# A change to a kernel

A Trainium2 kernel in Tile. Each change is traced through the code before it is run; then its result is given, and at the end why.

## The inputs

The reference program's inputs, by name, type and shape:

~~~text
x: float32 [64, 32, 256]
ctx_1024: float32 [64, 257, 256]
L0_xattn_Wq: float32 [256, 256]
L0_xattn_bq: float32 [256]
L0_xattn_Wk: float32 [256, 256]
L0_xattn_bk: float32 [256]
L0_xattn_Wv: float32 [256, 256]
L0_xattn_bv: float32 [256]
L0_xattn_Wo: float32 [256, 256]
L0_xattn_bo: float32 [256]
L0_attn_Wqkv: float32 [256, 768]
L0_attn_bqkv: float32 [768]
L0_attn_Wout: float32 [256, 256]
L0_attn_bout: float32 [256]
L0_attn_Wgate: float32 [256, 256]
L0_attn_bgate: float32 [256]
L0_attn_pos_bias: float32 [40, 16]
L0_ffn_w_gate: float32 [768, 256]
L0_ffn_w_up: float32 [768, 256]
L0_ffn_w_down: float32 [256, 768]
L1_xattn_Wq: float32 [256, 256]
L1_xattn_bq: float32 [256]
L1_xattn_Wk: float32 [256, 256]
L1_xattn_bk: float32 [256]
L1_xattn_Wv: float32 [256, 256]
L1_xattn_bv: float32 [256]
L1_xattn_Wo: float32 [256, 256]
L1_xattn_bo: float32 [256]
L1_attn_Wqkv: float32 [256, 768]
L1_attn_bqkv: float32 [768]
L1_attn_W1p: float32 [256, 64]
L1_attn_W2p: float32 [256, 64]
L1_attn_plucker_scale: float32 [16]
L1_attn_Wout: float32 [256, 256]
L1_attn_bout: float32 [256]
L1_ffn_w1_w: float32 [1024, 256]
L1_ffn_w1_s: float32 [1024]
L1_ffn_w2_w: float32 [1024, 256]
L1_ffn_w2_s: float32 [1024]
L1_ffn_h1_w: float32 [1024, 1024]
L1_ffn_h1_s: float32 [1024]
L1_ffn_h2_w: float32 [1024, 1024]
L1_ffn_h2_s: float32 [1024]
L1_ffn_w3_w: float32 [256, 1024]
L1_ffn_w3_s: float32 [256]
~~~

## The kernel

This version passes the check below.

~~~python
from contextlib import ExitStack
import numpy as np
import concourse.bass as bass
import concourse.tile as tile
from concourse import bass_isa, mybir
from concourse._compat import with_exitstack
from concourse.masks import make_identity
F32 = mybir.dt.float32
F32R = mybir.dt.float32r
I32 = mybir.dt.int32
AF = mybir.ActivationFunctionType
ALU = mybir.AluOpType
AX = mybir.AxisListType
PSUM = bass.MemoryType.PSUM
B, L, D, S = 64, 32, 256, 257
H, HD = 16, 16
NT = B * L
P = 128
NTILE = NT // P
NST = NTILE // 4
ST = 4 * P
SK = S - 1
F0 = 768
F1 = 1024
NEG = -1.0e30
MAGIC = 12582912.0
QMAX = 32767.0
EPS = 1e-5
_COLS = {}
_n = 0
for _name, _w in (
    ("x0_bq", 2), ("x0_bk", 2), ("a0_bq", 2), ("a0_bk", 2), ("a0_bg", 2),
    ("x1_bq", 2), ("x1_bk", 2), ("a1_bq", 2), ("a1_bk", 2), ("plk", 1),
    ("w1_s", 8), ("w2_s", 8), ("h1_s", 8), ("h2_s", 8),
):
    _COLS[_name] = (_n, _n + _w)
    _n += _w
NCOL = _n
_ROWS = {n: i for i, n in enumerate(
    ("x0_bv", "x0_bo", "a0_bv", "a0_bo", "x1_bv", "x1_bo", "a1_bv", "a1_bo", "w3_s"))}
NROW = len(_ROWS)
F1_W = (("f1_w1", 2, F1), ("f1_w2", 2, F1), ("f1_h1", 8, F1), ("f1_h2", 8, F1), ("f1_w3", 8, D))
M_H8, M_H16, M_CAUSAL, M_BATCH, M_J = 0, 8, 24, 56, 60
NMASK = M_J + 96
def bc(ap, axis, n):
    a = ap.unsqueeze(axis)
    shape = list(a.shape)
    shape[axis] = n
    return a.to_broadcast(shape)
@with_exitstack
def tile_perceiver(ctx: ExitStack, tc: tile.TileContext, d: dict, out: bass.AP):
    nc = tc.nc
    const = ctx.enter_context(tc.tile_pool(name="const", bufs=1))
    small = ctx.enter_context(tc.tile_pool(name="small", bufs=3))
    ps = {}
    def psum_plan(stack, **bufs):
        ps.clear()
        for tag, n in bufs.items():
            ps[tag] = stack.enter_context(tc.tile_pool(name=f"ps_{tag}", bufs=n, space=PSUM))
    def bank(tag):
        tag = tag if tag in ps else "mm"
        return ps[tag].tile([P, 512], F32, tag=tag, name=tag)
    def mm_bank(i):
        return bank("mm") if i % 2 == 0 or "sc" not in ps else bank("sc")
    x = const.tile([P, NTILE, D], F32, tag="x", name="x")
    x_view = d["x"].rearrange("(t p) e -> p t e", p=P)
    for st in range(NST):
        nc.sync.dma_start(x[:, 4 * st : 4 * st + 4, :], x_view[:, 4 * st : 4 * st + 4, :])
    cols = const.tile([P, NCOL], F32, tag="cols", name="cols")
    nc.scalar.dma_start(cols, d["cols"])
    masks = const.tile([P, NMASK], F32, tag="masks", name="masks")
    nc.scalar.dma_start(masks, d["masks"])
    w3_s = const.tile([P, D], F32, tag="w3_s", name="w3_s")
    nc.scalar.dma_start(
        w3_s, d["rows"][_ROWS["w3_s"] * D : (_ROWS["w3_s"] + 1) * D].partition_broadcast(P)
    )
    upto_f1 = ExitStack()
    rowp = upto_f1.enter_context(tc.tile_pool(name="rowp", bufs=1))
    rows = rowp.tile([P, NROW, D], F32, tag="rows", name="rows")
    nc.scalar.dma_start(
        rows.rearrange("p r e -> p (r e)"), d["rows"].partition_broadcast(P)
    )
    posb = rowp.tile([P, H, L], F32, tag="posb", name="posb")
    nc.scalar.dma_start(posb.rearrange("p h s -> p (h s)"), d["posb"])
    ident = const.tile([P, P], F32, tag="ident", name="ident")
    make_identity(nc, ident)
    eps = const.tile([P, 1], F32, tag="eps", name="eps")
    nc.gpsimd.memset(eps, EPS)
    def col(name, i=0):
        a = _COLS[name][0] + i
        return cols[:, a : a + 1]
    def row(name):
        return rows[:, _ROWS[name], :]
    h8 = masks[:, M_H8 : M_H8 + 8]
    h16 = masks[:96, M_H16 : M_H16 + 16]
    causal = masks[:, M_CAUSAL : M_CAUSAL + L]
    bmask = masks[:, M_BATCH : M_BATCH + 4]
    jmat = masks[:96, M_J : M_J + 96]
    posb2 = rowp.tile([P, 2, 2, 2, 4, L], F32, tag="posb2", name="posb2")
    posr = posb.rearrange("p (m r h) s -> p m r h s", m=2, r=2)
    for i2 in range(2):
        for m in range(2):
            for r in range(2):
                nc.vector.tensor_tensor(posb2[:, r, i2, m], posr[:, m, r], bc(causal, 1, 4), ALU.add)
    posb2 = posb2.rearrange("p r i m h s -> p (r i m h) s")
    mask0 = bc(causal, 1, 32)
    h4 = const.tile([P, 4], F32, tag="h4", name="h4")
    nc.vector.tensor_tensor(h4, h8[:, 0:4], h8[:, 4:8], ALU.add)
    bias_of_head = {}
    for _b in ("x0_bk", "a0_bk", "a1_bk"):
        bh = const.tile([P, 2, 4], F32, tag=f"bh_{_b}", name=f"bh_{_b}")
        c0 = _COLS[_b][0]
        nc.vector.tensor_tensor(bh, bc(cols[:, c0 : c0 + 2], 2, 4), bc(h4, 1, 2), ALU.mult)
        bias_of_head[_b] = bh
    half_bg = const.tile([P, 2], F32, tag="half_bg", name="half_bg")
    a = _COLS["a0_bg"][0]
    nc.vector.tensor_scalar(half_bg, cols[:, a : a + 2], 0.5, None, ALU.mult)
    def load_w(pool, name, n, kt=2):
        w = pool.tile([P, kt, n], F32, tag=name, name=name)
        nc.sync.dma_start(w, d[name].rearrange("(k p) n -> p k n", p=P))
        return w
    def ln_stats(t0, n, tag):
        st6 = small.tile([P, n, 6], F32, tag=f"st6{tag}", name="st6", bufs=1)
        mv = small.tile([P, n, 2], F32, tag=f"mv{tag}", name="mv", bufs=2)
        for i in range(n):
            nc.vector.bn_stats(st6[:, i, :], x[:, t0 + i, :])
            nc.vector.bn_aggr(mv[:, i, :], st6[:, i, :])
        std = small.tile([P, n], F32, tag=f"std{tag}", name="std", bufs=1)
        nc.scalar.activation(std, mv[:, :, 1], AF.Sqrt, bias=eps)
        rstd = small.tile([P, n], F32, tag=f"rstd{tag}", name="rstd", bufs=2)
        nc.vector.reciprocal(rstd, std)
        return mv, rstd
    def ln_transposed(pool, t0, stats, i0, dst):
        mv, rstd = stats
        xns = []
        for i in range(4):
            xn = pool.tile([P, D], F32, tag="xn", name="xn", bufs=3)
            nc.vector.tensor_scalar(
                xn, x[:, t0 + i, :], mv[:, i0 + i, 0:1], rstd[:, i0 + i : i0 + i + 1],
                ALU.subtract, ALU.mult,
            )
            xns.append(xn)
        for k in range(2):
            pt = bank("tr" if "tr" in ps else "mm")
            for i in range(4):
                nc.tensor.transpose(
                    pt[:, i * P : (i + 1) * P], xns[i][:, k * P : (k + 1) * P], ident
                )
            nc.scalar.copy(dst[:, k, :], pt)
    def proj_T(w, c0, src, i):
        pm = mm_bank(i)
        for k in range(2):
            nc.tensor.matmul(
                pm, lhsT=w[:, k, c0 : c0 + P], rhs=src[:, k, :], start=(k == 0), stop=(k == 1)
            )
        return pm
    def proj_qk(pool, w, c0, src, bias, tag):
        o = pool.tile([P, 2, ST], F32, tag=tag, name=tag, bufs=2)
        for m in range(2):
            pm = proj_T(w, c0 + m * P, src, m)
            nc.scalar.activation(o[:, m, :], pm, AF.Identity, bias=col(bias, m))
        return o
    def proj_k_spread(pool, w, c0, src, bias):
        kb = pool.tile([P, 2, 16, 4, L], F32, tag="kb", name="kb", bufs=2)
        bh = bias_of_head[bias]
        for m in range(2):
            pm = proj_T(w, c0 + m * P, src, 0)
            for h in range(4):
                nc.scalar.activation(
                    kb[:, m, :, h, :],
                    pm.rearrange("p (b l) -> p b l", l=L),
                    AF.Identity,
                    bias=bh[:, m, h : h + 1],
                    scale=h4[:, h : h + 1],
                )
        return kb
    def row2(pool, name):
        r2 = pool.tile([P, 2, D], F32, tag="row2", name="row2", bufs=1)
        nc.gpsimd.tensor_copy(r2, bc(row(name), 1, 2))
        return r2
    def proj_v(w, c0, src, r2, vz):
        for p2 in range(2):
            pm = bank("mm")
            for i2 in range(2):
                i = 2 * p2 + i2
                for k in range(2):
                    nc.tensor.matmul(
                        pm[:, i2 * D : (i2 + 1) * D],
                        lhsT=src[:, k, i * P : (i + 1) * P],
                        rhs=w[:, k, c0 : c0 + D],
                        start=(k == 0), stop=(k == 1),
                    )
            nc.vector.tensor_tensor(
                vz[:, 2 * p2 : 2 * p2 + 2].rearrange("p i q c e -> p (i q) c e")[:, :, 0:3:2, :],
                pm.rearrange("p (q c e) -> p q c e", c=2, e=HD),
                r2.rearrange("p i (q c e) -> p (i q) c e", c=2, e=HD),
                ALU.add,
            )
    def pair_scores(qT, kb, ip, extra=None):
        sc = ps["sc2"].tile([P, 2, 512], F32, tag="sc2", name="sc2")
        for i2 in range(2):
            i = 2 * ip + i2
            c0 = i2 * 256
            if extra is not None:
                lT, jbs = extra
                jb = jbs[i2].rearrange("p b (m r h) s -> p b r m (h s)", m=2, r=2)
                for b in range(4):
                    at = i * P + b * L
                    for r in range(2):
                        nc.tensor.matmul(
                            sc[b * L : (b + 1) * L, r, c0 : c0 + 256],
                            lhsT=lT[:, at : at + L],
                            rhs=jb[:, b, r],
                            start=True, stop=False,
                        )
            for m in range(2):
                for b in range(4):
                    at = i * P + b * L
                    for r in range(2):
                        rs = slice(64 * r, 64 * r + 64)
                        nc.tensor.matmul(
                            sc[b * L : (b + 1) * L, r, c0 + m * P : c0 + (m + 1) * P],
                            lhsT=qT[rs, m, at : at + L],
                            rhs=kb[rs, m, 4 * i + b].rearrange("p h s -> p (h s)"),
                            start=extra is None, stop=extra is None or m == 1,
                        )
        return sc
    def pair_weights(pool, sc, mask):
        sm = pool.tile([P, 32, L], F32, tag="sm", name="sm", bufs=2)
        nc.vector.tensor_tensor(
            sm, sc.rearrange("p r (x s) -> p (r x) s", s=L), mask, ALU.add
        )
        mx = small.tile([P, 32], F32, tag="mx", name="mx")
        nc.vector.tensor_reduce(mx, sm, AX.X, ALU.max)
        nc.vector.tensor_tensor(sm, sm, bc(mx, 2, L), ALU.subtract)
        pe = sm
        nc.scalar.activation(pe, sm, AF.Exp)
        yield
        sums = small.tile([P, 32], F32, tag="sums", name="sums")
        nc.vector.tensor_reduce(sums, pe, AX.X, ALU.add)
        rec = small.tile([P, 32], F32, tag="rec2", name="rec2")
        nc.vector.reciprocal(rec, sums)
        nc.vector.tensor_tensor(pe, pe, bc(rec, 2, L), ALU.mult)
        pt = pool.tile([P, 32, L], F32, tag="pt", name="pt", bufs=1)
        nc.vector.transpose(
            pt.rearrange("p x l -> p (x l)"), pe.rearrange("p x l -> p (x l)")
        )
        pb = pool.tile([P, 32, 4, L], F32, tag="pb", name="pb", bufs=2)
        for b in range(4):
            nc.scalar.activation(pb[:, :, b, :], pt, AF.Copy, scale=bmask[:, b : b + 1])
        return pb
    def pair_out(pool, t, ip, pb, vz, w, gate=None):
        po = bank("o")
        for i2 in range(2):
            for m in range(2):
                for h2 in range(2):
                    for j in range(4):
                        h8 = 2 * j + h2
                        nc.tensor.matmul(
                            po[32 * j : 32 * j + 32, i2 * 256 + m * P : i2 * 256 + (m + 1) * P],
                            lhsT=vz[:, 2 * ip + i2, 4 * m + j, h2 : h2 + 2, :].rearrange(
                                "p c e -> p (c e)"
                            ),
                            rhs=pb[:, (h8 // 4) * 16 + i2 * 8 + m * 4 + h8 % 4].rearrange(
                                "p b l -> p (b l)"
                            ),
                            start=(h2 == 0), stop=(h2 == 1),
                        )
        oT = pool.tile([P, 2, 2, P], F32, tag="oT2", name="oT2", bufs=2)
        if gate is None:
            nc.scalar.copy(oT, po.rearrange("p (i m n) -> p i m n", i=2, m=2))
        else:
            nc.vector.tensor_tensor(
                oT, po.rearrange("p (i m n) -> p i m n", i=2, m=2),
                gate.rearrange("p m (i n) -> p i m n", i=2), ALU.mult,
            )
        yield
        py = bank("o")
        for i2 in range(2):
            for m in range(2):
                nc.tensor.matmul(
                    py[:, i2 * D : (i2 + 1) * D], lhsT=oT[:, i2, m, :], rhs=w[:, m, :],
                    start=(m == 0), stop=(m == 1),
                )
        xs = x[:, t : t + 2, :]
        nc.vector.tensor_tensor(xs, py.rearrange("p (i e) -> p i e", i=2), xs, ALU.add)
    def pair(pool, st, ip, qT, kb, vz, mask, w, gate=None, extra=None):
        sc = pair_scores(qT, kb, ip, extra)
        pb = yield from pair_weights(pool, sc, mask)
        yield from pair_out(pool, 4 * st + 2 * ip, ip, pb, vz, w, gate)
    def pair_pipeline(prelude, pair_):
        going = []
        def step():
            for gen in list(going):
                if next(gen, going) is going:
                    going.remove(gen)
        now = prelude(0)
        for st in range(NST):
            for ip in range(2):
                going.append(pair_(st, ip, now))
                step()
                if ip == 0 and st + 1 < NST:
                    ahead = prelude(st + 1)
            now = ahead
        while going:
            step()
    def add_row(st, name):
        xs = x[:, 4 * st : 4 * st + 4, :]
        nc.gpsimd.tensor_tensor(xs, xs, bc(row(name), 1, 4), ALU.add)
    def value_tiles(pool):
        vzs = []
        for n in range(2):
            vz = pool.tile([P, 4, 8, 3, HD], F32, tag=f"vz{n}", name=f"vz{n}", bufs=1)
            nc.gpsimd.memset(vz, 0.0)
            vzs.append(vz)
        return vzs
    with (
        ExitStack() as psx,
        tc.tile_pool(name="w_l0", bufs=1) as wp,
        tc.tile_pool(name="l0", bufs=1) as pool,
    ):
        psum_plan(psx, mm=2, o=2, sc2=2)
        x0_wk = load_w(wp, "x0_wk", D)
        cT = wp.tile([P, 2, NT], F32, tag="cT", name="cT")
        c_view = d["ctx32T"].rearrange("(k p) n -> p k n", p=P)
        nc.sync.dma_start(cT[:, :, :ST], c_view[:, :, :ST])
        x0_wq = load_w(wp, "x0_wq", D)
        x0_wv = load_w(wp, "x0_wv", D)
        x0_wo = load_w(wp, "x0_wo", D)
        for st in range(1, NST):
            nc.sync.dma_start(cT[:, :, st * ST : (st + 1) * ST], c_view[:, :, st * ST : (st + 1) * ST])
        a0_wqkv = load_w(wp, "a0_wqkv", 3 * D)
        a0_wg = load_w(wp, "a0_wg", D)
        a0_wo = load_w(wp, "a0_wo", D)
        vzs = value_tiles(pool)
        stats = ln_stats(0, NTILE, "all")
        r2 = row2(pool, "x0_bv")
        def prelude_x0(st, r2=r2):
            xT = pool.tile([P, 2, ST], F32, tag="xT", name="xT", bufs=2)
            ln_transposed(pool, 4 * st, stats, 4 * st, xT)
            add_row(st, "x0_bo")
            cs = cT[:, :, st * ST : (st + 1) * ST]
            kb = proj_k_spread(pool, x0_wk, 0, cs, "x0_bk")
            qT = proj_qk(pool, x0_wq, 0, xT, "x0_bq", "qT")
            proj_v(x0_wv, 0, cs, r2, vzs[st % 2])
            return kb, qT
        def pair_x0(st, ip, pre):
            kb, qT = pre
            return pair(pool, st, ip, qT, kb, vzs[st % 2], mask0, x0_wo)
        pair_pipeline(prelude_x0, pair_x0)
        r2 = row2(pool, "a0_bv")
        def prelude_a0(st, r2=r2):
            xT = pool.tile([P, 2, ST], F32, tag="xT", name="xT", bufs=2)
            ln_transposed(pool, 4 * st, ln_stats(4 * st, 4, "st"), 0, xT)
            add_row(st, "a0_bo")
            kb = proj_k_spread(pool, a0_wqkv, D, xT, "a0_bk")
            qT = proj_qk(pool, a0_wqkv, 0, xT, "a0_bq", "qT")
            gate = pool.tile([P, 2, ST], F32, tag="gate", name="gate", bufs=2)
            for m in range(2):
                pm = proj_T(a0_wg, m * P, xT, m)
                nc.scalar.activation(
                    gate[:, m, :], pm, AF.Tanh, bias=half_bg[:, m : m + 1], scale=0.5
                )
            nc.vector.tensor_scalar(gate, gate, 0.5, 0.5, ALU.mult, ALU.add)
            proj_v(a0_wqkv, 2 * D, xT, r2, vzs[st % 2])
            return kb, qT, gate
        def pair_a0(st, ip, pre):
            kb, qT, gate = pre
            return pair(
                pool, st, ip, qT, kb, vzs[st % 2], posb2, a0_wo,
                gate[:, :, ip * 2 * P : (ip + 1) * 2 * P],
            )
        pair_pipeline(prelude_a0, pair_a0)
    w_l1 = upto_f1.enter_context(tc.tile_pool(name="w_l1", bufs=1))
    x1_wq = load_w(w_l1, "x1_wq", D)
    x1_wk = load_w(w_l1, "x1_wk", D)
    x1_wv = load_w(w_l1, "x1_wv", D)
    x1_wo = load_w(w_l1, "x1_wo", D)
    a1_wqkv = load_w(w_l1, "a1_wqkv", 3 * D)
    a1_wp = load_w(w_l1, "a1_wp", P)
    a1_wo = load_w(w_l1, "a1_wo", D)
    NF = F0 // P
    ps4 = ExitStack()
    psum_plan(ps4, tr=2, mm=2, sc=2, o=2)
    with tc.tile_pool(name="w_f0", bufs=1) as wp:
        wupT = wp.tile([P, 2, F0], F32, tag="wupT", name="wupT")
        wgtT = wp.tile([P, 2, F0], F32, tag="wgtT", name="wgtT")
        wdnT = wp.tile([P, NF, D], F32, tag="wdnT", name="wdnT")
        def round_(t):
            nc.vector.tensor_scalar(t, t, MAGIC, MAGIC, ALU.add, ALU.subtract)
        with tc.tile_pool(name="deq", bufs=1) as pool:
            for name, dst, no, ni in (
                ("f0_up", wupT, F0, D), ("f0_gt", wgtT, F0, D), ("f0_dn", wdnT, D, F0),
            ):
                a = no // P
                w = pool.tile([P, a, ni], F32, tag="w", name="w", bufs=2)
                nc.sync.dma_start(w, d[name].rearrange("(a p) i -> p a i", p=P))
                nb = a * ni // 32
                wb = w.rearrange("p a (n e) -> p (a n) e", e=32)
                s = pool.tile([P, nb], F32, tag="s", name="s", bufs=2)
                nc.vector.tensor_reduce(s, wb, AX.X, ALU.max, apply_absolute_value=True)
                nc.vector.tensor_scalar(s, s, 1.0 / 7.0, 1e-12, ALU.mult, ALU.max)
                rs = pool.tile([P, nb], F32, tag="rs", name="rs", bufs=2)
                nc.vector.reciprocal(rs, s)
                nc.vector.tensor_tensor(wb, wb, bc(rs, 2, 32), ALU.mult)
                round_(wb)
                nc.vector.tensor_tensor(wb, wb, bc(s, 2, 32), ALU.mult)
                blocks = [(k, j) for k in range(ni // P) for j in range(a)]
                for n0 in range(0, len(blocks), 2):
                    pt = bank("tr")
                    k, j0 = blocks[n0]
                    for n, (_, j) in enumerate(blocks[n0 : n0 + 2]):
                        nc.tensor.transpose(
                            pt[:, n * P : (n + 1) * P], w[:, j, k * P : (k + 1) * P], ident
                        )
                    nc.scalar.copy(dst[:, k, j0 * P : (j0 + 2) * P], pt[:, : 2 * P])
        with tc.tile_pool(name="f0", bufs=1) as pool:
            def scale_of(mx, tag):
                m1 = small.tile([P, 1], F32, tag="m1", name="m1")
                nc.vector.tensor_reduce(m1, mx, AX.X, ALU.max)
                m2 = small.tile([P, 1], F32, tag="m2", name="m2")
                nc.gpsimd.partition_all_reduce(m2, m1, P, bass_isa.ReduceOp.max)
                s = small.tile([P, 1], F32, tag=f"s{tag}", name="s", bufs=1)
                nc.vector.tensor_scalar(s, m2, 1.0 / QMAX, 1e-12, ALU.mult, ALU.max)
                r = small.tile([P, 1], F32, tag=f"r{tag}", name="r", bufs=1)
                nc.vector.reciprocal(r, s)
                return s, r
            def qdq(t, sr, eng):
                s, r = sr
                eng.tensor_scalar(t, t, r, MAGIC, ALU.mult, ALU.add)
                eng.tensor_scalar(t, t, MAGIC, s, ALU.subtract, ALU.mult)
            xT = pool.tile([P, 2, NST, ST], F32, tag="xT", name="xT")
            mx = small.tile([P, 2 * NST], F32, tag="mx_x", name="mx_x", bufs=1)
            stats = ln_stats(0, NTILE, "all")
            for st in range(NST):
                ln_transposed(pool, 4 * st, stats, 4 * st, xT[:, :, st, :])
                for k in range(2):
                    nc.vector.tensor_reduce(
                        mx[:, 2 * st + k : 2 * st + k + 1], xT[:, k, st, :], AX.X, ALU.max,
                        apply_absolute_value=True,
                    )
            sr = scale_of(mx, "x")
            for st in range(NST):
                qdq(xT[:, :, st, :], sr, nc.vector)
            u = pool.tile([P, NF, NT], F32, tag="u", name="u")
            g = pool.tile([P, NF, NT], F32, tag="g", name="g")
            srs = []
            for w, t, tag in ((wgtT, g, "g"), (wupT, u, "u")):
                mx = small.tile([P, NF], F32, tag=f"mx_{tag}", name="mx", bufs=1)
                for m in range(NF):
                    for n in range(NST):
                        pm = mm_bank(n)
                        for k in range(2):
                            nc.tensor.matmul(
                                pm, lhsT=w[:, k, m * P : (m + 1) * P], rhs=xT[:, k, n, :],
                                start=(k == 0), stop=(k == 1),
                            )
                        nc.scalar.copy(t[:, m, n * ST : (n + 1) * ST], pm)
                    nc.vector.tensor_reduce(
                        mx[:, m : m + 1], t[:, m, :], AX.X, ALU.max, apply_absolute_value=True
                    )
                srs.append(scale_of(mx, tag))
            mx = small.tile([P, NF, 2], F32, tag="mx_h", name="mx_h", bufs=1)
            HT = NT // 2
            for m in range(NF):
                for n in range(2):
                    gm = g[:, m, n * HT : (n + 1) * HT]
                    qdq(gm, srs[0], nc.vector)
                    sg = pool.tile([P, HT], F32, tag="sg", name="sg", bufs=2)
                    nc.scalar.activation(sg, gm, AF.Sigmoid)
                    nc.vector.tensor_scalar(sg, sg, 65536.0, 65535.0, ALU.mult, ALU.min)
                    round_(sg)
                    nc.vector.scalar_tensor_tensor(
                        gm, sg, 1.0 / 65536.0, gm, ALU.mult, ALU.mult
                    )
                    nc.vector.tensor_reduce(
                        mx[:, m, n : n + 1], gm, AX.X, ALU.max, apply_absolute_value=True
                    )
                qdq(u[:, m, :], srs[1], nc.gpsimd)
            sr = scale_of(mx.rearrange("p m n -> p (m n)"), "h")
            mx = small.tile([P, NF], F32, tag="mx_o", name="mx_o", bufs=1)
            for m in range(NF):
                qdq(g[:, m, :], sr, nc.vector)
                nc.vector.tensor_tensor(u[:, m, :], g[:, m, :], u[:, m, :], ALU.mult)
                nc.vector.tensor_reduce(
                    mx[:, m : m + 1], u[:, m, :], AX.X, ALU.max, apply_absolute_value=True
                )
            sr = scale_of(mx, "o")
            for n in range(NST):
                qdq(u[:, :, n * ST : (n + 1) * ST], sr, nc.vector)
                for t in range(4 * n, 4 * n + 4):
                    po = bank("o")
                    for m in range(NF):
                        nc.tensor.matmul(
                            po[:, :D], lhsT=u[:, m, t * P : (t + 1) * P], rhs=wdnT[:, m, :],
                            start=(m == 0), stop=(m == NF - 1),
                        )
                    nc.vector.tensor_tensor(x[:, t, :], po[:, :D], x[:, t, :], ALU.add)
    ps4.close()
    ps4 = ExitStack()
    psum_plan(ps4, s4=1, mm=3, o=1)
    ctx_v = d["ctxT"].rearrange("(k p) b s -> p k b s", p=P)
    with tc.tile_pool(name="x1", bufs=1) as pool:
        bv2 = pool.tile([P, 2, D], F32, tag="bv2", name="bv2")
        nc.gpsimd.tensor_copy(bv2, bc(row("x1_bv"), 1, 2))
        h2m = pool.tile([P, 2], F32, tag="h2m", name="h2m")
        nc.vector.tensor_reduce(h2m, h8.rearrange("p (r h) -> p h r", h=2), AX.X, ALU.add)
        h2one = pool.tile([P, 2], F32, tag="h2one", name="h2one")
        nc.vector.tensor_scalar(h2one, h2m, 4.0, None, ALU.mult)
        cts = {}
        def load_ctx(b2):
            if b2 < B // 2:
                cts[b2] = pool.tile([P, 2, 2, S], F32, tag="ct", name="ct", bufs=4)
                for k in range(2):
                    nc.sync.dma_start(cts[b2][:, k], ctx_v[:, k, 2 * b2 : 2 * b2 + 2, :])
        for b2 in range(3):
            load_ctx(b2)
        lost = small.tile([P, 22], F32, tag="lost", name="lost", bufs=1)
        def check_weights():
            c = 0
            for name, kt, n in F1_W:
                v = d[name].rearrange("(k p) n -> p k n", p=P)
                step = F1 // n
                for k in range(0, kt, step):
                    w = pool.tile([P, step, n], F32, tag="wck", name="wck", bufs=2)
                    nc.sync.dma_start(w, v[:, k : k + step, :])
                    r = pool.tile([P, step, n], F32R, tag="wckr", name="wckr", bufs=2)
                    nc.scalar.copy(r, w)
                    nc.vector.tensor_tensor(w, w, r.bitcast(F32), ALU.subtract)
                    nc.vector.tensor_reduce(
                        lost[:, c : c + 1], w.rearrange("p k n -> p (k n)"), AX.X, ALU.max,
                        apply_absolute_value=True,
                    )
                    c += 1
                    yield
        checking = check_weights()
        def spread2(qT, i):
            qb = pool.tile([P, 2, 4, 2, L], F32, tag="qb", name="qb", bufs=2)
            for m in range(2):
                nc.vector.tensor_tensor(
                    qb[:, m],
                    bc(qT[:, m, i * P : (i + 1) * P].rearrange("p (b l) -> p b l", b=4), 2, 2),
                    bc(bc(h2m, 1, 4), 3, L),
                    ALU.mult,
                )
            return qb
        def last_values(t):
            cx = pool.tile([P, 2, 4, L], F32, tag="cx", name="cx", bufs=2)
            for pp in range(2):
                ct = cts[2 * t + pp]
                nc.gpsimd.tensor_copy(cx[:, :, 2 * pp : 2 * pp + 2, :], bc(ct[:, :, :, SK], 3, L))
            pm = bank("mm")
            for k in range(2):
                nc.tensor.matmul(
                    pm[:, :D], lhsT=cx[:, k].rearrange("p b l -> p (b l)"), rhs=x1_wv[:, k, :],
                    start=(k == 0), stop=(k == 1),
                )
            vx = pool.tile([P, D], F32, tag="vx", name="vx", bufs=2)
            nc.vector.tensor_tensor(vx, pm[:, :D], row("x1_bv"), ALU.add)
            return vx
        def attend(b, qb):
            j = b % 4
            ct = cts[b // 2][:, :, b % 2, :]
            kb = pool.tile([P, 2, S], F32, tag="kb", name="kb", bufs=2)
            for m in range(2):
                pm = bank("mm")
                for k in range(2):
                    nc.tensor.matmul(
                        pm[:, :S], lhsT=x1_wk[:, k, m * P : (m + 1) * P], rhs=ct[:, k, :],
                        start=(k == 0), stop=(k == 1),
                    )
                nc.scalar.activation(kb[:, m, :], pm[:, :S], AF.Identity, bias=col("x1_bk", m))
            vb = pool.tile([P, 2, D], F32, tag="vb", name="vb", bufs=3)
            pm = bank("mm")
            for c in range(2):
                for k in range(2):
                    nc.tensor.matmul(
                        pm[:, c * D : (c + 1) * D], lhsT=ct[:, k, c * P : (c + 1) * P],
                        rhs=x1_wv[:, k, :], start=(k == 0), stop=(k == 1),
                    )
            nc.vector.tensor_tensor(vb.rearrange("p c e -> p (c e)"), pm, bv2.rearrange("p c e -> p (c e)"), ALU.add)
            sc = ps["s4"].tile([P, 4, 512], F32, tag="s4", name="s4")
            for m in range(2):
                for r in range(4):
                    rs = slice(32 * r, 32 * r + 32)
                    nc.tensor.matmul(
                        sc[64 * m : 64 * m + 64, r, :S],
                        lhsT=qb[rs, m, j].rearrange("p h l -> p (h l)"),
                        rhs=kb[rs, m, :],
                        start=True, stop=True,
                    )
            nm = small.tile([P, 4], F32, tag="nm", name="nm", bufs=3)
            nc.vector.tensor_reduce(nm, sc[:, :, :S], AX.X, ALU.max, negate=True)
            pe = pool.tile([P, 4, S], F32, tag="pe", name="pe", bufs=2)
            sums = small.tile([P, 4], F32, tag="sums4", name="sums", bufs=3)
            for r in range(4):
                nc.scalar.activation(
                    pe[:, r, :], sc[:, r, :S], AF.Exp, bias=nm[:, r : r + 1],
                    accum_out=sums[:, r : r + 1],
                )
            rec = small.tile([P, 4], F32, tag="rec4", name="rec", bufs=3)
            nc.vector.reciprocal(rec, sums)
            for r in range(4):
                nc.vector.tensor_scalar(pe[:, r, :], pe[:, r, :], rec[:, r : r + 1], None, ALU.mult)
            return pe, vb
        def weigh(b, pe, vb, po, px):
            j = b % 4
            pT = pool.tile([P, 2, 4, P], F32, tag="pT", name="pT", bufs=2)
            for c in range(2):
                pt = bank("mm")
                for r in range(4):
                    nc.tensor.transpose(
                        pt[:, r * P : (r + 1) * P], pe[:, r, c * P : (c + 1) * P], ident
                    )
                dst = pT[:, c].rearrange("p g n -> p (g n)")
                if c == 1:
                    nc.vector.tensor_copy(dst, pt)
                else:
                    nc.scalar.copy(dst, pt)
            for m in range(2):
                for c in range(2):
                    for r in range(4):
                        nc.tensor.matmul(
                            po[32 * r : 32 * r + 32, j * P + m * 64 : j * P + (m + 1) * 64],
                            lhsT=vb[:, c, m * P + 32 * r : m * P + 32 * r + 32],
                            rhs=pT[:, c, r, m * 64 : (m + 1) * 64],
                            start=(c == 0), stop=(c == 1),
                        )
            x4 = px.rearrange("p (m r h) -> p m r h", m=2, r=4)
            to = slice(j * L, (j + 1) * L)
            for q in range(4):
                nc.vector.tensor_copy(x4[to, q // 2, :, q % 2], pe[q * L : (q + 1) * L, :, SK])
        def close(t, po, px, vx):
            tmp = pool.tile([P, H, HD], F32, tag="tmpx", name="tmpx", bufs=2)
            nc.gpsimd.tensor_tensor(
                tmp, vx.rearrange("p (h e) -> p h e", e=HD), bc(px, 2, HD), ALU.mult
            )
            pv = po.rearrange("p (b m h l) -> p m h b l", b=4, m=2, h=2)
            o1 = pool.tile([P, 2, 4, L], F32, tag="o1", name="o1", bufs=2)
            for m in range(2):
                nc.scalar.activation(o1[:, m], pv[:, m, 0], AF.Copy, scale=h2one[:, 0:1])
            for m in range(2):
                nc.vector.scalar_tensor_tensor(
                    o1[:, m], pv[:, m, 1], h2one[:, 1:2], o1[:, m], ALU.mult, ALU.add
                )
            yield
            pt = bank("mm")
            for k in range(2):
                nc.tensor.transpose(
                    pt[:, k * P : (k + 1) * P],
                    tmp.rearrange("p h e -> p (h e)")[:, k * P : (k + 1) * P],
                    ident,
                )
            oT = pool.tile([P, 2, P], F32, tag="oT", name="oT", bufs=2)
            nc.vector.tensor_tensor(
                oT, pt[:, : 2 * P].rearrange("p (k n) -> p k n", k=2),
                o1.rearrange("p m b l -> p m (b l)"), ALU.add,
            )
            yield
            py = bank("mm")
            for k in range(2):
                nc.tensor.matmul(
                    py[:, :D], lhsT=oT[:, k, :], rhs=x1_wo[:, k, :], start=(k == 0), stop=(k == 1)
                )
            nc.vector.tensor_tensor(x[:, t, :], py[:, :D], x[:, t, :], ALU.add)
        stats = ln_stats(0, NTILE, "all")
        def queries(st):
            xT = pool.tile([P, 2, ST], F32, tag="xT", name="xT", bufs=2)
            ln_transposed(pool, 4 * st, stats, 4 * st, xT)
            add_row(st, "x1_bo")
            return proj_qk(pool, x1_wq, 0, xT, "x1_bq", "qT")
        pending, closing = None, iter(())
        qT = queries(0)
        for t in range(NTILE):
            qb = spread2(qT, t % 4)
            po = None
            px = pool.tile([P, H], F32, tag="px", name="px", bufs=2)
            for j in range(4):
                b = 4 * t + j
                if b % 2 == 0:
                    load_ctx(b // 2 + 3)
                if j == 0:
                    vx = last_values(t)
                pe, vb = attend(b, qb)
                if b % 2 == 1:
                    next(checking, None)
                next(closing, None)
                if pending is not None:
                    weigh(*pending[:5])
                    if j == 0:
                        closing = close(t - 1, *pending[3:])
                        next(closing)
                if j == 0:
                    po = bank("o")
                pending = (b, pe, vb, po, px, vx)
            if t % 4 == 3 and t + 1 < NTILE:
                qT = queries(t // 4 + 1)
        weigh(*pending[:5])
        for gen in (closing, close(NTILE - 1, *pending[3:])):
            for _ in gen:
                pass
    ps4.close()
    with ExitStack() as psx, tc.tile_pool(name="a1", bufs=1) as pool:
        psum_plan(psx, mm=2, o=2, sc2=2)
        vzs = value_tiles(pool)
        NP = 4 * H
        def lines_of(st, xT):
            p1 = pool.tile([P, 4, 64], F32, tag="p1", name="p1")
            p2 = pool.tile([P, 4, 64], F32, tag="p2", name="p2")
            pm = bank("mm")
            for i in range(4):
                for k in range(2):
                    nc.tensor.matmul(
                        pm[:, i * P : (i + 1) * P], lhsT=xT[:, k, i * P : (i + 1) * P],
                        rhs=a1_wp[:, k, :], start=(k == 0), stop=(k == 1),
                    )
            pm4 = pm.rearrange("p (i c) -> p i c", i=4)
            nc.scalar.copy(p1, pm4[:, :, 0:64])
            nc.scalar.copy(p2, pm4[:, :, 64:128])
            a = p1.rearrange("p i (h c) -> p (i h) c", c=4)
            b = p2.rearrange("p i (h c) -> p (i h) c", c=4)
            ln = pool.tile([P, NP, 6], F32, tag="ln", name="ln")
            tmp = pool.tile([P, NP, 6], F32, tag="lt", name="lt")
            c0 = 0
            for f in range(3):
                n = 3 - f
                fa = a[:, :, f : f + 1].to_broadcast([P, NP, n])
                fb = b[:, :, f : f + 1].to_broadcast([P, NP, n])
                sl = slice(c0, c0 + n)
                nc.vector.tensor_tensor(ln[:, :, sl], b[:, :, f + 1 : 4], fa, ALU.mult)
                nc.vector.tensor_tensor(tmp[:, :, sl], a[:, :, f + 1 : 4], fb, ALU.mult)
                c0 += n
            nc.vector.tensor_tensor(ln, ln, tmp, ALU.subtract)
            nc.vector.tensor_tensor(tmp, ln, ln, ALU.mult)
            ss = pool.tile([P, NP], F32, tag="ss", name="ss", bufs=2)
            nc.vector.tensor_reduce(ss, tmp, AX.X, ALU.add)
            nc.vector.tensor_scalar(ss, ss, 1e-24, None, ALU.max)
            nc.scalar.activation(ss, ss, AF.Sqrt)
            rn = pool.tile([P, NP], F32, tag="rn", name="rn", bufs=2)
            nc.vector.reciprocal(rn, ss)
            nc.vector.tensor_tensor(ln, ln, bc(rn, 2, 6), ALU.mult)
            lf = ln.rearrange("p (i h) c -> p i (h c)", i=4)
            pt = bank("mm")
            for i in range(4):
                nc.tensor.transpose(pt[:96, i * P : (i + 1) * P], lf[:, i, :], ident)
            lT = pool.tile([96, ST], F32, tag="lT", name="lT", bufs=2)
            nc.scalar.copy(lT, pt[:96, :])
            pj = bank("mm")
            nc.tensor.matmul(pj[:96, :], lhsT=jmat, rhs=lT, start=True, stop=True)
            jT = pool.tile([96, ST], F32, tag="jT", name="jT", bufs=2)
            nc.scalar.activation(jT, pj[:96, :], AF.Copy, scale=col("plk")[:96])
            return lT, jT
        r2 = row2(pool, "a1_bv")
        def prelude_a1(st, r2=r2):
            xT = pool.tile([P, 2, ST], F32, tag="xT", name="xT")
            ln_transposed(pool, 4 * st, ln_stats(4 * st, 4, "st"), 0, xT)
            add_row(st, "a1_bo")
            lT, jT = lines_of(st, xT)
            kb = proj_k_spread(pool, a1_wqkv, D, xT, "a1_bk")
            qT = proj_qk(pool, a1_wqkv, 0, xT, "a1_bq", "qT")
            proj_v(a1_wqkv, 2 * D, xT, r2, vzs[st % 2])
            return kb, qT, lT, jT
        def pair_a1(st, ip, pre):
            kb, qT, lT, jT = pre
            jbs = []
            for i in (2 * ip, 2 * ip + 1):
                jb = pool.tile([96, 4, H, L], F32, tag="jb", name="jb", bufs=2)
                nc.gpsimd.tensor_tensor(
                    jb,
                    bc(jT[:, i * P : (i + 1) * P].rearrange("p (b l) -> p b l", b=4), 2, H),
                    bc(bc(h16, 1, 4), 3, L),
                    ALU.mult,
                )
                jbs.append(jb)
            yield from pair(pool, st, ip, qT, kb, vzs[st % 2], mask0, a1_wo, extra=(lT, jbs))
        pair_pipeline(prelude_a1, pair_a1)
    MF = F1 // P
    out_v = out.rearrange("(t p) e -> p t e", p=P)
    lost1 = small.tile([P, 1], F32, tag="lost1", name="lost1", bufs=1)
    nc.vector.tensor_reduce(lost1, lost, AX.X, ALU.max)
    lost2 = small.tile([P, 1], F32, tag="lost2", name="lost2", bufs=1)
    nc.gpsimd.partition_all_reduce(lost2, lost1, P, bass_isa.ReduceOp.max)
    flag = small.tile([P, 1], I32, tag="flag", name="flag", bufs=1)
    nc.vector.tensor_scalar(flag, lost2, 0.0, None, ALU.is_gt)
    upto_f1.close()
    general = nc.values_load(flag[0:1, 0:1], min_val=0, max_val=1)
    def add_out(pool, t, po):
        y = pool.tile([P, D], F32, tag="y", name="y", bufs=2)
        nc.vector.tensor_tensor(y, po[:, :D], w3_s, ALU.mult)
        nc.vector.tensor_tensor(y, y, x[:, t, :], ALU.add)
        nc.sync.dma_start(out_v[:, t, :], y)
    def feed_forward_exact(ctx):
        psum_plan(ctx, tr=2, mm=4, o=2)
        wp = ctx.enter_context(tc.tile_pool(name="w_f1", bufs=1))
        pool = ctx.enter_context(tc.tile_pool(name="f1", bufs=1))
        w = {}
        with tc.tile_pool(name="f1_raw", bufs=1) as raw:
            for name, kt, n in F1_W:
                w[name] = wp.tile([P, kt, n], F32R, tag=name, name=name)
                v = d[name].rearrange("(k p) n -> p k n", p=P)
                step = F1 // n
                for k in range(0, kt, step):
                    c = raw.tile([P, step, n], F32, tag="raw", name="raw", bufs=4)
                    nc.sync.dma_start(c, v[:, k : k + step, :])
                    if (k // step) % 2 == 0:
                        nc.vector.tensor_copy(w[name][:, k : k + step, :], c)
                    else:
                        nc.scalar.copy(w[name][:, k : k + step, :], c)
        def mm2(pm, w, k0, c0, hl, n, kt):
            for k in range(kt):
                for part in range(2):
                    nc.tensor.matmul(
                        pm, lhsT=w[:, k, c0 : c0 + P], rhs=hl[k][:, part, :],
                        start=(k == 0 and part == 0), stop=(k == kt - 1 and part == 1),
                    )
        def split(src, dst):
            nc.vector.tensor_copy(dst[:, 0, :], src)
            nc.vector.tensor_tensor(dst[:, 1, :], src, dst[:, 0, :].bitcast(F32), ALU.subtract)
        def parts():
            return pool.tile([P, 2, ST], F32R, tag="hl", name="hl", bufs=15)
        for st in range(NST):
            mv, rstd = ln_stats(4 * st, 4, "st")
            xns = []
            for i in range(4):
                xn = pool.tile([P, D], F32, tag="xn", name="xn", bufs=4)
                nc.vector.tensor_scalar(
                    xn, x[:, 4 * st + i, :], mv[:, i, 0:1], rstd[:, i : i + 1],
                    ALU.subtract, ALU.mult,
                )
                xns.append(xn)
            xT = []
            for k in range(2):
                pt = bank("tr")
                for i in range(4):
                    nc.tensor.transpose(
                        pt[:, i * P : (i + 1) * P], xns[i][:, k * P : (k + 1) * P], ident
                    )
                hl = pool.tile([P, 2, ST], F32R, tag="xT", name="xT", bufs=2)
                nc.scalar.copy(hl[:, 0, :], pt)
                nc.vector.tensor_tensor(hl[:, 1, :], pt, hl[:, 0, :].bitcast(F32), ALU.subtract)
                xT.append(hl)
            h = []
            for m in range(MF):
                pa = bank("mm")
                mm2(pa, w["f1_w1"], 0, m * P, xT, ST, 2)
                pb = bank("mm")
                mm2(pb, w["f1_w2"], 0, m * P, xT, ST, 2)
                sl = pool.tile([P, ST], F32, tag="sl", name="sl", bufs=2)
                nc.scalar.activation(sl, pa, AF.Silu, scale=col("w1_s", m))
                nc.vector.scalar_tensor_tensor(
                    sl, pb, col("w2_s", m), sl, ALU.mult, ALU.mult
                )
                hl = parts()
                split(sl, hl)
                h.append(hl)
            for name, sc in (("f1_h1", "h1_s"), ("f1_h2", "h2_s")):
                hn = []
                for m in range(MF):
                    pm = bank("mm")
                    mm2(pm, w[name], 0, m * P, h, ST, MF)
                    g = pool.tile([P, ST], F32, tag="sl", name="g", bufs=2)
                    nc.scalar.activation(g, pm, AF.Gelu, scale=col(sc, m))
                    hl = parts()
                    split(g, hl)
                    hn.append(hl)
                h = hn
            for i in range(4):
                po = bank("o")
                for k in range(MF):
                    for part in range(2):
                        nc.tensor.matmul(
                            po[:, :D], lhsT=h[k][:, part, i * P : (i + 1) * P],
                            rhs=w["f1_w3"][:, k, :],
                            start=(k == 0 and part == 0), stop=(k == MF - 1 and part == 1),
                        )
                add_out(pool, 4 * st + i, po)
    def feed_forward(ctx):
        psum_plan(ctx, tr=2, mm=2, sc=2, o=2)
        wp = ctx.enter_context(tc.tile_pool(name="w_f1", bufs=1))
        pool = ctx.enter_context(tc.tile_pool(name="f1", bufs=1))
        w = {name: load_w(wp, name, n, kt=kt) for name, kt, n in F1_W}
        for st in range(NST):
            xT = pool.tile([P, 2, ST], F32, tag="xT", name="xT", bufs=1)
            ln_transposed(pool, 4 * st, ln_stats(4 * st, 4, "st"), 0, xT)
            h = pool.tile([P, MF, ST], F32, tag="h", name="h", bufs=2)
            for m in range(MF):
                pa = proj_T(w["f1_w1"], m * P, xT, 0)
                sl = pool.tile([P, ST], F32, tag="sl", name="sl", bufs=2)
                nc.scalar.activation(sl, pa, AF.Silu, scale=col("w1_s", m))
                pb = proj_T(w["f1_w2"], m * P, xT, 1)
                nc.vector.scalar_tensor_tensor(
                    h[:, m, :], pb, col("w2_s", m), sl, ALU.mult, ALU.mult
                )
            for name, sc in (("f1_h1", "h1_s"), ("f1_h2", "h2_s")):
                hn = pool.tile([P, MF, ST], F32, tag="h", name="h", bufs=2)
                for m in range(MF):
                    pm = mm_bank(m)
                    for k in range(MF):
                        nc.tensor.matmul(
                            pm, lhsT=w[name][:, k, m * P : (m + 1) * P], rhs=h[:, k, :],
                            start=(k == 0), stop=(k == MF - 1),
                        )
                    nc.scalar.activation(hn[:, m, :], pm, AF.Gelu, scale=col(sc, m))
                h = hn
            for i in range(4):
                po = bank("o")
                for k in range(MF):
                    nc.tensor.matmul(
                        po[:, :D], lhsT=h[:, k, i * P : (i + 1) * P], rhs=w["f1_w3"][:, k, :],
                        start=(k == 0), stop=(k == MF - 1),
                    )
                add_out(pool, 4 * st + i, po)
    with tc.If(general == 0) as cmp:
        with ExitStack() as arm:
            feed_forward_exact(arm)
    with cmp.Else():
        with ExitStack() as arm:
            feed_forward(arm)
def _masks():
    m = np.zeros((P, NMASK), np.float32)
    p = np.arange(P)
    m[p, M_H8 + p // HD] = 0.25
    m[p[:96], M_H16 + p[:96] // 6] = 1.0
    m[:, M_CAUSAL : M_CAUSAL + L] = np.where(np.arange(L)[None] <= (p % L)[:, None], 0.0, NEG)
    m[p, M_BATCH + p // L] = 1.0
    for c, sign in enumerate((1.0, -1.0, 1.0, 1.0, -1.0, 1.0)):
        for h in range(H):
            m[6 * h + c, M_J + 6 * h + 5 - c] = sign
    return m
def _layout(a):
    T = np.ascontiguousarray
    x0, a0, f0 = (lambda n: a["L0_xattn_" + n]), (lambda n: a["L0_attn_" + n]), (lambda n: a["L0_ffn_" + n])
    x1, a1, f1 = (lambda n: a["L1_xattn_" + n]), (lambda n: a["L1_attn_" + n]), (lambda n: a["L1_ffn_" + n])
    ctx = a["ctx_1024"]
    plk = np.zeros((P, 1), np.float32)
    plk[:96, 0] = np.repeat(a1("plucker_scale"), 6)
    parts = {
        "x0_bq": x0("bq"), "x0_bk": x0("bk"),
        "a0_bq": a0("bqkv")[:D], "a0_bk": a0("bqkv")[D : 2 * D], "a0_bg": a0("bgate"),
        "x1_bq": x1("bq"), "x1_bk": x1("bk"),
        "a1_bq": a1("bqkv")[:D], "a1_bk": a1("bqkv")[D : 2 * D],
        "w1_s": f1("w1_s"), "w2_s": f1("w2_s"), "h1_s": f1("h1_s"), "h2_s": f1("h2_s"),
    }
    cols = [plk if n == "plk" else parts[n].reshape(-1, P).T for n in _COLS]
    rows = {
        "x0_bv": x0("bv"), "x0_bo": x0("bo"), "a0_bv": a0("bqkv")[2 * D :], "a0_bo": a0("bout"),
        "x1_bv": x1("bv"), "x1_bo": x1("bo"), "a1_bv": a1("bqkv")[2 * D :], "a1_bo": a1("bout"),
        "w3_s": f1("w3_s"),
    }
    off = np.maximum(np.arange(P)[:, None] % L - np.arange(L)[None], 0)
    posb = a0("pos_bias")[off].transpose(0, 2, 1).reshape(P, H * L)
    return {
        "x": a["x"].reshape(NT, D),
        "ctxT": T(ctx.transpose(2, 0, 1)),
        "ctx32T": T(ctx[:, :L].transpose(2, 0, 1)).reshape(D, NT),
        "cols": T(np.concatenate(cols, axis=1)),
        "rows": T(np.concatenate([rows[n] for n in _ROWS])),
        "masks": _masks(),
        "posb": T(posb),
        "x0_wq": T(x0("Wq").T), "x0_wk": T(x0("Wk").T), "x0_wv": T(x0("Wv").T), "x0_wo": T(x0("Wo").T),
        "a0_wqkv": a0("Wqkv"), "a0_wg": a0("Wgate"), "a0_wo": a0("Wout"),
        "f0_up": f0("w_up"), "f0_gt": f0("w_gate"), "f0_dn": f0("w_down"),
        "x1_wq": T(x1("Wq").T), "x1_wk": T(x1("Wk").T), "x1_wv": T(x1("Wv").T), "x1_wo": T(x1("Wo").T),
        "a1_wqkv": a1("Wqkv"), "a1_wp": T(np.concatenate([a1("W1p"), a1("W2p")], axis=1)),
        "a1_wo": a1("Wout"),
        "f1_w1": T(f1("w1_w").T), "f1_w2": T(f1("w2_w").T), "f1_h1": T(f1("h1_w").T),
        "f1_h2": T(f1("h2_w").T), "f1_w3": T(f1("w3_w").T),
    }
def kernel(**inputs):
    import concourse.bacc as _bacc
    from concourse.bass_utils import run_bass_kernel_spmd as _run
    nc = _bacc.Bacc("TRN2", target_bir_lowering=False, num_devices=1)
    arrays, aps = {}, {}
    for name, a in _layout({k: np.asarray(v) for k, v in inputs.items()}).items():
        a = np.ascontiguousarray(a)
        arrays[f"in_{name}_dram"] = a
        aps[name] = nc.dram_tensor(
            f"in_{name}_dram", a.shape, mybir.dt.from_np(a.dtype), kind="ExternalInput"
        ).ap()
    out = nc.dram_tensor("out_0_dram", (NT, D), F32, kind="ExternalOutput").ap()
    with tile.TileContext(nc) as tc:
        tile_perceiver(tc, aps, out)
    r = _run(nc, [arrays], core_ids=[0])
    return np.asarray(r.results[0]["out_0_dram"]).reshape(B, L, D)
~~~

## The check

Each version is built for the chip and then run in the instruction-level simulator with its race detector on. The run must end, and the outputs must be finite and agree with the reference within bounds. A version can fail by a data race, a semaphore race, a deadlock, NaN or inf, wrong values, a read of memory that it has not written, or a refusal by the build. The simulator fills memory that was never written with NaN and refuses most reads of bytes that still belong to an earlier tile. Tile gives a tile its slot at its first write; tiles of one tag take their slots in the order in which the code first writes them, while other ready work may be reordered; a deadlock over slots is found when the kernel is built. The race detector takes semaphore waits and drains, with what follows from them, as order. Queue order serves between TensorE's matmuls and transposes, except in the row-tile case below; on another engine it does not order a compute instruction's write after an earlier compute instruction's read, whatever the distance. It also counts as data races, when nothing orders them, two engines on one PSUM bank and 32-partition quadrant, reads included; two matmuls from different row tiles of one tiling mode into one bank and quadrant; and two Pool instructions in which different Q7 cores both read or both write the same 16 partitions, the cores being counted from each operand's start partition. A wait on an engine's compute instruction covers its earlier compute instructions. Most reads of SBUF or PSUM bytes last written under another tensor's name are refused, padding included.

## Change 1, to the kernel above

~~~diff
--- before.py
+++ after.py
@@ -371,6 +371,8 @@
                 gate[:, :, ip * 2 * P : (ip + 1) * 2 * P],
             )
         pair_pipeline(prelude_a0, pair_a0)
+    w_f1a = ctx.enter_context(tc.tile_pool(name="w_f1a", bufs=1, side="right"))
+    f1_first = {}
     w_l1 = upto_f1.enter_context(tc.tile_pool(name="w_l1", bufs=1))
     x1_wq = load_w(w_l1, "x1_wq", D)
     x1_wk = load_w(w_l1, "x1_wk", D)
@@ -524,7 +526,12 @@
                 for k in range(0, kt, step):
                     w = pool.tile([P, step, n], F32, tag="wck", name="wck", bufs=2)
                     nc.sync.dma_start(w, v[:, k : k + step, :])
-                    r = pool.tile([P, step, n], F32R, tag="wckr", name="wckr", bufs=2)
+                    if kt == 2:
+                        if name not in f1_first:
+                            f1_first[name] = w_f1a.tile([P, kt, n], F32R, tag=name, name=name)
+                        r = f1_first[name][:, k : k + step, :]
+                    else:
+                        r = pool.tile([P, step, n], F32R, tag="wckr", name="wckr", bufs=2)
                     nc.scalar.copy(r, w)
                     nc.vector.tensor_tensor(w, w, r.bitcast(F32), ALU.subtract)
                     nc.vector.tensor_reduce(
@@ -793,19 +800,15 @@
         psum_plan(ctx, tr=2, mm=4, o=2)
         wp = ctx.enter_context(tc.tile_pool(name="w_f1", bufs=1))
         pool = ctx.enter_context(tc.tile_pool(name="f1", bufs=1))
-        w = {}
-        with tc.tile_pool(name="f1_raw", bufs=1) as raw:
-            for name, kt, n in F1_W:
-                w[name] = wp.tile([P, kt, n], F32R, tag=name, name=name)
-                v = d[name].rearrange("(k p) n -> p k n", p=P)
-                step = F1 // n
-                for k in range(0, kt, step):
-                    c = raw.tile([P, step, n], F32, tag="raw", name="raw", bufs=4)
-                    nc.sync.dma_start(c, v[:, k : k + step, :])
-                    if (k // step) % 2 == 0:
-                        nc.vector.tensor_copy(w[name][:, k : k + step, :], c)
-                    else:
-                        nc.scalar.copy(w[name][:, k : k + step, :], c)
+        w = dict(f1_first)
+        for name, kt, n in F1_W[2:]:
+            w[name] = wp.tile([P, kt, n], F32R, tag=name, name=name)
+            v = d[name].rearrange("(k p) n -> p k n", p=P)
+            step = F1 // n
+            for k in range(0, kt, step):
+                c = pool.tile([P, step, n], F32, tag="raw", name="raw", bufs=4)
+                nc.sync.dma_start(c, v[:, k : k + step, :])
+                nc.any.tensor_copy(w[name][:, k : k + step, :], c)
         def mm2(pm, w, k0, c0, hl, n, kt):
             for k in range(kt):
                 for part in range(2):
~~~

### Trace

1. The diff, hunk by hunk.
 - Hunk 1 opens pool `w_f1a` in `ctx` with `side="right"`, after the l0 pools close and before `w_l1`. It also adds an empty dict, `f1_first`.
 - Hunk 2, in `check_weights`: for `kt == 2` the rounded copy `r` becomes a slice of a lasting `[P, 2, 1024]` F32R tile, tag `f1_w1` or `f1_w2`. The other weights keep `wckr`.
 - Hunk 3, in `feed_forward_exact`: `w` starts from `f1_first`. Only `F1_W[2:]` is loaded, staged through tag `raw` in pool `f1` (bufs 4) and copied by `nc.any.tensor_copy`. The pool `f1_raw` goes.

2. Who writes the kept tiles, and are they complete before the first read? For `f1_w1`, `kt`=2 and n=1024, so `step`=1 and k=0,1; `f1_w2` is the same. Generator trips 1 to 4 therefore write `[:, 0:1]` and `[:, 1:2]` of each tile with `nc.scalar.copy(r, w)`. `next(checking, None)` runs at every odd b, 32 times, against 2+2+8+8+2 = 22 trips, so all four run, at b = 1, 3, 5, 7. The exact arm reads `w["f1_w1"]` and `w["f1_w2"]` through the same tile objects, so the bytes carry the same name. The reads are whole `[:, k, c0:c0+P]` with k in 0..1. Complete.

3. Could the comparison race on the lasting tile? The scalar copy writes slice k, then the vector subtract reads `r.bitcast(F32)`; Tile derives that dependency. Slice k is written once, so there is no later overwrite. At trip 5 (`f1_h1`, k=0) the path returns to `wckr` with two slots. `lost` columns 0 to 21 are still each written. Nothing open here.

4. Is the rounded operand legal? The tile is F32R written by ScalarE from F32, as `wckr` was. In the exact arm both matmul operands are F32R: the weight slice and the `hl` parts. `nc.any.tensor_copy` goes to ScalarE or VectorE, both used for this cast before; both operands are in SBUF. Closed.

5. Staging in the exact arm: `raw` has 4 slots. `f1_h1` has 8 chunks of 4096 bytes, `f1_h2` has 8, and `f1_w3` has 2 chunks of `[P, 4, 256]`, also 4096 bytes. Chunk 5 waits for the copy of one of chunks 1 to 4, which needs only its own DMA and an idle engine. No later consumer of `w` holds a `raw` slot, so no cycle forms. Removing `f1_raw` takes away its release at pool end, but `raw` no longer shares bytes with any other tag, so no wait is lost that matters.

6. The other arm loads `f1_w1` into its own pool `w_f1` under `load_w`; it does not read the kept tiles. `w_f1a` closes only with `ctx`, after both arms, while `upto_f1` closes earlier. The right side keeps this from breaking the order of the left pools.

7. Space in the exact arm, in bytes per partition.
 - `const`: x 16384, cols 224, masks 640, w3_s 1024, ident 512, small ones about 192, giving 18976.
 - `small`: about 3424 over all tags.
 - `w_f1a`: 16384.
 - `w_f1`: 32768+32768+8192 = 73728.
 - `f1`: raw 16384, hl 15×4096 = 61440, xT 8192, xn 4096, sl 4096, y 2048 = 96256.
 
 The total is 208768. The Trainium skill (SBUF) puts the usable space at about 208 KiB, 224 less 16 of DMA scratch, that is 212992. It fits, and it equals the old sum, because the weights only moved.

8. What else is live while `w_f1a` is open? It is opened before the f0 phase and never closed before the end, so the f0 pools sit beside it.
 - `const` + `small`: 22400.
 - `rowp`: rows 9×1024 = 9216, posb 2048, posb2 4096 = 15360. Still open, since `upto_f1` closes much later.
 - `w_l1`: four of 2048, 6144, 1024, 2048 = 17408.
 - `w_f0`: 3×6144 = 18432.
 - `f0`: xT 2×4×512×4 = 16384; u 6×2048×4 = 49152; g 49152; sg 2×4096 = 8192; xn 3×1024 = 3072; together 125952.
 
 Without the new pool: 22400+15360+17408+18432+125952 = 199552, which fits. With 16384 more it is 215936.

9. Does 215936 exceed the limit? Against 212992 it is 2944 bytes over. Dropping every padding byte saves a few hundred bytes at most, so rounding does not close it. Could the two kept tiles borrow space only from their first write, in the x1 phase? A slot is given at first write, but the slot belongs to a pool whose extent stands between opening and closing, and that spans f0. No printed line closes or delays this pool. Whether the builder reserves a pool only as its tags appear is not printed.

10. The x1 phase, for completeness: its pool is roughly 95 KiB beside 55168 bytes of const, small, rowp and w_l1 plus the 16384. It fits easily. PSUM plans are unchanged.

11. Weighing: data flow, names, dtypes and slot order of the moved weights all hold. The one fault found is the overlap of `w_f1a` with the f0 pools, about 2.9 KiB past the usable partition. It would be met while the kernel is built, on every schedule, ahead of any run. The forecast is a refusal for lack of space; the doubt left is the exact limit and the moment at which a pool's space is taken.

Verdict before the run: the build refuses it (chance of passing: 32 in 100).

### Result

The version was refused by the build.

~~~text
ValueError: Not enough space for pool "f0" with 123 kb per partition, max_allocated=0 in MemoryType.SB. There was 119.96875 kb per partition left
  Pool allocated at kernel.py:419
  line 985, in kernel: tile_perceiver(tc, aps, out)
~~~

## Trying a fix

Steps 8 and 9 found it: "f0" wants 123 kb, 125952 bytes, with 119.96875 kb left beside the early 16384-byte `w_f1a`. The same slip awaits pool `a1`: 142336 bytes against 141280. Hence later opening, and `x1` weights released before `a1`.

~~~diff
--- before.py
+++ after.py
@@ -372,11 +372,11 @@
             )
         pair_pipeline(prelude_a0, pair_a0)
-    w_f1a = ctx.enter_context(tc.tile_pool(name="w_f1a", bufs=1, side="right"))
-    f1_first = {}
     w_l1 = upto_f1.enter_context(tc.tile_pool(name="w_l1", bufs=1))
-    x1_wq = load_w(w_l1, "x1_wq", D)
-    x1_wk = load_w(w_l1, "x1_wk", D)
-    x1_wv = load_w(w_l1, "x1_wv", D)
-    x1_wo = load_w(w_l1, "x1_wo", D)
+    upto_a1 = ExitStack()
+    w_x1 = upto_a1.enter_context(tc.tile_pool(name="w_x1", bufs=1))
+    x1_wq = load_w(w_x1, "x1_wq", D)
+    x1_wk = load_w(w_x1, "x1_wk", D)
+    x1_wv = load_w(w_x1, "x1_wv", D)
+    x1_wo = load_w(w_x1, "x1_wo", D)
     a1_wqkv = load_w(w_l1, "a1_wqkv", 3 * D)
     a1_wp = load_w(w_l1, "a1_wp", P)
@@ -502,4 +502,6 @@
     ps4 = ExitStack()
     psum_plan(ps4, s4=1, mm=3, o=1)
+    w_f1a = ctx.enter_context(tc.tile_pool(name="w_f1a", bufs=1, side="right"))
+    f1_first = {}
     ctx_v = d["ctxT"].rearrange("(k p) b s -> p k b s", p=P)
     with tc.tile_pool(name="x1", bufs=1) as pool:
@@ -708,4 +710,5 @@
                 pass
     ps4.close()
+    upto_a1.close()
     with ExitStack() as psx, tc.tile_pool(name="a1", bufs=1) as pool:
         psum_plan(psx, mm=2, o=2, sc2=2)
~~~

Without `w_f1a`, `f0` finds 139232 bytes for its 125952. Closing `w_x1` frees 8192, so `a1` has 149472 for 142336. The exact arm totals about 208768 and leaves roughly 4 KiB. Left pools still close in reverse order. The remaining risk is a fault in the untried staging of the exact arm or in the kept tiles' reuse of f0 bytes; both rest on dependencies that Tile derives. Chance of passing: 87 in 100.

The patched version passed the check.

The pass confirms that both pools fit once `w_f1a` opens later and `w_x1` closes early; the patched version was not run on a chip. The patch cures the fault for the check and keeps the change. The shortage in `a1` rests on a recount. It gives up the `x1` weights' separate bytes, which `a1` may now reuse. `posb`, last read for `posb2`, was another place to save 2048 bytes.

## Why change 1 failed

The rule is in the message: a pool's bytes count from its opening to its closing, even before its first write. Before the change the two rounded weights passed through `wckr` in the x1 pool and were loaded again in the exact arm, so neither `f0` nor `a1` had to stand beside them. The build stops at the first pool that does not fit, so a later shortage stays unseen.

On a chip. The build refuses this version, so no program exists and nothing reaches a chip.

The trace in hindsight. Steps 8 and 9 decided it. Slightly off: the "2944 bytes over" of step 9. The message's shortage is 3104 bytes, 160 more, and the printed code does not show which of the sum and the limit of 212992 is off. Step 10's "roughly 95 KiB" for x1 prints no sum; the tags come to 95680 bytes, about 93 KiB, so its conclusion holds. Step 5's "no longer shares bytes" suggests a difference that is not there: no pool of the exact arm opened after `f1_raw` closed, so `raw` shared bytes with no other tag of that arm before either. No step sums `a1`, where `w_f1a` is open too: a recount leaves it 1056 bytes short, which the patched version also mends. The doubt in step 9, whether a pool is reserved before its tags are written, is settled: it is.

To carry over. When a change adds a pool that stays open across several phases, add its bytes to every phase between opening and closing, not only to the phases that write or read it.
